# A change to a kernel

A Trainium2 kernel in raw Bass. Each change is traced through the code before it is run; then its result is given, and at the end why.

## The inputs

From the reference program:

~~~python
kernel_name = 'mk_sandwich_d2_jaxref_r8_a6b464'
~~~

The reference program's inputs, by name, type and shape:

~~~text
L0_attn_x: float32 [8, 256, 256]
L0_attn_Wq: float32 [256, 256]
L0_attn_Wk: float32 [256, 256]
L0_attn_Wv: float32 [256, 256]
L0_attn_Wo: float32 [256, 256]
L0_ffn_Wr: float32 [64, 256]
L0_ffn_router_bias: float32 [64]
L0_ffn_affinity: float32 [64, 4]
L0_ffn_te_W1: float32 [128, 256]
L0_ffn_te_b1: float32 [128]
L0_ffn_te_W2: float32 [4, 128]
L0_ffn_te_b2: float32 [4]
L0_ffn_Wg: float32 [64, 256, 64]
L0_ffn_Wu: float32 [64, 256, 64]
L0_ffn_Wd: float32 [64, 64, 256]
L0_ffn_Sg: float32 [2, 256, 256]
L0_ffn_Su: float32 [2, 256, 256]
L0_ffn_Sd: float32 [2, 256, 256]
L1_attn_Wq: float32 [128, 256]
L1_attn_Wk: float32 [128, 256]
L1_attn_Wv: float32 [256, 256]
L1_attn_Wog: float32 [256, 256]
L1_attn_Wig: float32 [8, 256]
L1_attn_big: float32 [8]
L1_attn_Wfg: float32 [8, 256]
L1_attn_bfg: float32 [8]
L1_attn_gamma: float32 [8, 32]
L1_attn_Wout: float32 [256, 256]
L1_ffn_w_gate: float32 [256, 1024]
L1_ffn_w_up: float32 [256, 1024]
L1_ffn_w_down: float32 [1024, 256]
~~~

## The kernel

This version passes the check below. Parts that the changes do not touch are left out, as marked.

~~~python
from contextlib import ExitStack
import numpy as np
import concourse.bass as bass
from concourse import mybir
ALU = mybir.AluOpType
ACT = mybir.ActivationFunctionType
AXX = mybir.AxisListType.X
F32 = mybir.dt.float32
F32R = mybir.dt.float32r
BF16 = mybir.dt.bfloat16
U32 = mybir.dt.uint32
P = 128
NB, T, D = 8, 256, 256
NT = NB * T // P
KC = D // P
NPASS = 2
NU = 2
NUNIT = NPASS * NU
H0, HD0 = 16, 16
H1, QK1, DV1 = 8, 16, 32
E, FE, TOPK, ND = 64, 64, 4, 4
NSH = 4
NJ = NSH
RING = 4
XB = 128
XPAIR = XB // 2
# ... lines 27 to 33 left out
class Chain:
    def __init__(self, eng, sem, base=0):
        self.eng, self.sem, self.base, self.n = eng, sem, base, 0
    def __call__(self, ins):
        self.n += 1
        ins.then_inc(self.sem, 1)
        self.eng.wait_ge(self.sem, self.base + self.n)
def build(nc, io, out):
    ctx = ExitStack()
    with ctx:
# ... lines 44 to 47 left out
        S = [ctx.enter_context(nc.psum_tensor(f"S{i}", [P, 512], F32)) for i in range(4)]
# ... lines 49 to 62 left out
        slots = sb("slots", [P, NT, TOPK], U32)
        wtop = sb("wtop", [P, NT, TOPK])
# ... lines 65 to 75 left out
            def view(shape, dt=F32):
                n = int(np.prod(shape[1:]))
                words = n if dt in (F32, U32) else (n + 1) // 2
                v = arena[0:shape[0], at[0]:at[0] + words]
                at[0] += words
                assert at[0] * 4 <= nbytes, (name, at[0] * 4)
                if dt != F32:
                    v = v.bitcast(dt)
                if len(shape) == 3:
                    v = v.rearrange("p (a b) -> p a b", b=shape[2])
                if len(shape) == 4:
                    v = v.rearrange("p (a b c) -> p a b c", b=shape[2], c=shape[3])
                return v
# ... lines 89 to 91 left out
        view, rewind = views("attn_w", 29 * 1024)
# ... lines 93 to 111 left out
        raw = sb("raw", [P, RING, BW])
# ... lines 113 to 136 left out
        view, rewind = views("work", 42 * 1024)
        xn = view([P, 2, D])
        xnT = view([P, KC, T])
        tmp = view([P, 2, D])
# ... lines 141 to 157 left out
        first_tile = dom.rearrange("p b e -> p (b e)").rearrange("p (e i) -> p e i", i=NT)
        top = view([P, NT, 8])
        topi = view([P, NT, 8], U32)
        topf = view([P, NT, 8])
        rmx = view([P, NT])
        rZ = view([P, NT])
        rS = view([P, NT])
        nblk = view([P, E])
        upto = view([P, E])
        slot0 = view([P, E])
        past = view([P, E])
        ebcol = view([P, 1])
# ... lines 170 to 178 stand in the diff
        view([P, 4, 512])
        tmp2 = view([P, 2, D])
        hb = view([P, 4, 512])
        ab = view([P, 4, 512])
        c1 = view([P, 1, 512], BF16)
        c2 = view([P, 2, 512], BF16)
        c3 = view([P, 3, 512], BF16)
        tallies = [view([P, 512], BF16) for _ in range(2)]
        rewind()
# ... lines 188 to 190 left out
        v1 = view([P, 2, H1, DV1 + 1])
# ... lines 192 to 199 left out
        ones1 = view([H1, T])
# ... lines 201 to 208 left out
        hT = view([P, KC, T])
        mu = view([P, 16])
        hv = view([P, 16])
        xn4 = view([P, 2, D])
        h1T = sb("h1T", [P, NB])
        tl = sb("tl", [NB, ND])
        tm = sb("tm", [NB, 1])
        td = sb("td", [NB, ND])
        names = """x_in w_a w_te w_raw0 w_raw1 w_raw2 w_raw3 w_ffn w_c pool_c const_done
            ln_mv ln_rs
            a_xn a_xt a_xtc a_qk a_q a_k a_vps a_v a_sc a_mx a_exp a_pt a_ptc a_pv a_ztc a_y
            a_wh a_wl a_xtl a_ztl a_norm a_yr a_xn2 a_x2t a_x2c a_xall a_xlo a_xm a_lg a_lgc
            t_h1 t_h1c t_lg t_sub t_exp t_td t_tT t_tx t_dom r_sub r_exp r_mask r_tot r_used r_slot r_ebc r_ebT r_eb r_w
            f_g f_u f_sg f_h f_hh f_hl f_wh f_wl f_blk f_rows
            z_in sh_o0 sh_o1 e_sc e_xt e_xc e_gu e_sg e_h e_dn e_y e_w0 e_w1 e_w2 e_w3 e_x0 e_x1 e_x2 e_x3
            e_o0 e_o1 e_o2 e_o3 m_in m_add
            c_xn c_xt c_xtc c_qk c_q c_k c_vog c_v c_eo c_gt c_tanh c_ef c_ls c_gates c_gT c_gcol c_em
            c_sd c_sc c_dec c_w c_pv c_hv c_hr c_ho c_hoT c_hoTc c_y c_xn4 c_x4t c_xhi c_xall c_ones
            d_g d_u d_sg d_h d_abs d_cmp d_hs d_hh d_hl d_dn d_x o_out
            turn_v turn_p turn_t ch0 chc0 cha chr chc chd chpa chpc chpd""".split()
        s = {n: sem(n) for n in names}
        xd = nc.dram_tensor("xd", (XB * P, D), F32, kind="Internal").ap()
        yd = nc.dram_tensor("yd", (XB * P, D), F32, kind="Internal").ap()
        shd = nc.dram_tensor("shd", (NT * P, D), F32, kind="Internal").ap()
        block = ctx.enter_context(nc.Block())
        def hold(eng, name):
            eng.sem_inc(s[name], 1)
# ... lines 236 to 240 left out
        def _(sp):
# ... lines 242 to 258 left out
            def shared_rows(p):
                for k in range(4):
                    sp.wait_ge(s["f_rows"], 4 * p + k + 1)
                    r0 = (8 * p + 2 * k) * P
                    sp.dma_start(shd[r0:r0 + 2 * P, :].rearrange("(t p) d -> p t d", p=P),
                                 shst[k % 2].rearrange("p (t d) -> p t d", d=D)).then_inc(s[f"sh_o{k % 2}"], 16)
            def expert_weights(i):
                if i >= RING:
                    sp.wait_ge(s["e_dn"], i - RING + 1)
                for b in range(2):
                    e = sp.value_load(ebrow[0:1, 2 * i + b:2 * i + b + 1], min_val=0, max_val=E - 1)
                    sp.dma_start(raw[:, i % RING, b * EW:(b + 1) * EW],
                                 io["experts"][bass.ds(e, 1)].squeeze(0)).then_inc(s[f"e_w{i % RING}"], 16)
            def expert_rows(i):
                sp.wait_ge(s["e_y"], i + 1)
                sp.dma_start(yd[i * 256:(i + 1) * 256, :].rearrange("(b p) d -> p b d", p=P),
                             ysb[:, i % RING].rearrange("p b h d -> p b (h d)")).then_inc(s[f"e_o{i % RING}"], 16)
            shared_rows(0)
            sp.wait_ge(s["f_wl"], NSH)
# ... lines 278 to 290 stand in the diff
                    sp.wait_ge(s["f_wl"], NSH + RING)
                sp.dma_start(raw[:], io["ffn"][half * RING:(half + 1) * RING].rearrange("n p w -> p n w")
                             ).then_inc(s["w_ffn"], 16)
            for u in range(NUNIT):
                sp.wait_ge(s["d_x"], u + 1)
                sp.dma_start(out[u * 512:(u + 1) * 512, :].rearrange("(n p) d -> p n d", p=P),
                             x_sb[:, 4 * u:4 * u + 4, :]).then_inc(s["o_out"], 16)
            sp.wait_ge(s["o_out"], 16 * NUNIT)
        @block.gpsimd
        def _(pool):
            ch = Chain(pool, s["pool_c"])
# ... lines 302 to 311 left out
            pool.iota(iop[:], [[0, 1]], base=0, channel_multiplier=1, allow_small_or_imprecise_dtypes=True)
            ch(pool.iota(iota[:], [[1, E]], base=0, channel_multiplier=0, allow_small_or_imprecise_dtypes=True))
            for m in (ident, identb):
                pool.affine_select(out=m[:], in_=m[:], compare_op=ALU.not_equal, fill=1.0, base=0,
                                   pattern=[[-1, P]], channel_multiplier=1)
            pool.affine_select(out=mask_ts[:], in_=mask_ts[:], compare_op=ALU.is_ge, fill=NEG, base=0,
                               pattern=[[-1, P]], channel_multiplier=1)
            pool.affine_select(out=mask_st[:], in_=mask_st[:], compare_op=ALU.is_ge, fill=NEG, base=0,
                               pattern=[[1, P]], channel_multiplier=-1)
            pool.affine_select(out=cumb[:], in_=cumb[:], compare_op=ALU.is_ge, fill=0.0, base=0,
                               pattern=[[-1, P]], channel_multiplier=1)
            ch(pool.affine_select(out=eye1[:], in_=eye1[:], compare_op=ALU.not_equal, fill=1.0, base=0,
                                  pattern=[[-1, H1]], channel_multiplier=1))
            pool.affine_select(out=eye1[:], in_=eye1[:], compare_op=ALU.not_equal, fill=1.0, base=-32,
# ... lines 326 to 331 left out
            with pool.Fori(0, 3 * NB) as e:
                ln_event(e, Chain(pool, s["chpa"], e))
            pool.wait_ge(s["z_in"], 128)
            pool.wait_ge(s["r_slot"], 1)
            for i in range(NT):
                for k in range(TOPK):
                    pool.indirect_dma_start(xd[:], bass.IndirectOffsetOnAxis(ap=slots[:, i, k:k + 1], axis=0),
                                            xn_all[:, i, :], None).then_inc(s["e_sc"], 16)
            pool.wait_ge(s["e_sc"], 16 * NT * TOPK)
            for i in range(XPAIR):
                if i >= RING:
                    pool.wait_ge(s["e_xt"], i - RING + 1)
                pool.dma_start(xg[:, i % RING], xd[i * 256:(i + 1) * 256, :].rearrange("(b p) d -> p b d", p=P)
# ... lines 345 to 359 stand in the diff
                    for k in range(TOPK):
                        pool.indirect_dma_start(gat[:, t, k, :], None, yd[:],
                                                bass.IndirectOffsetOnAxis(ap=slots[:, 2 * b + t, k:k + 1], axis=0)
                                                ).then_inc(s["m_in"], 16)
            def head_event(b, cp):
                pool.wait_ge(s["c_hv"], b + 1)
                hold(pool, "turn_p")
                cp(pool.tensor_scalar(hv, hv, 1.0 / DV1, HEAD_EPS, ALU.mult, ALU.add))
                pool.tensor_tensor(hv, hv, mhalf[:], ALU.pow).then_inc(s["c_hr"], 1)
            cp = Chain(pool, s["chpc"])
# ... lines 370 to 375 stand in the diff
                for k in range(4 if 0 < b < NB - 1 else 2):
                    ln_event(e + k, cp)
                if b + 2 < NB:
                    gathers(b + 2)
                head_event(b, cp)
            for k in range(2):
                ln_event(base + 4 * NB - 2 + k, cp)
            base += 4 * NB
            cp = Chain(pool, s["chpd"])
            for i in range(STEPS + 4):
# ... lines 386 to 391 left out
                if i < STEPS and u and n in (5, 6):
                    ln_event(base + 2 * (u - 1) + n - 5, cp)
            for k in range(2):
                ln_event(base + 2 * (NUNIT - 1) + k, cp)
        @block.scalar
        def _(act):
# ... lines 398 to 442 left out
            act.wait_ge(s["t_h1"], 1)
            act.wait_ge(s["w_te"], 96)
            act.activation(h1T[:], S[3][:, 0:NB], ACT.Gelu, bias=te_b1[:, 0:1], scale=1.0 / T).then_inc(s["t_h1c"], 1)
            def high_weights(j):
                act.wait_ge(s[f"w_raw{j}"], 16)
                act.activation(wpart[:, j, 0, :], raw[:, j, :], ACT.Copy).then_inc(s["f_wh"], 1)
            def experts(p):
                for n in range(NU * NJ):
                    j, m = n // NU, n % NU
                    act.wait_ge(s["f_g"], p * NU * NJ + n + 1)
                    if p * NU * NJ + n >= 2:
                        act.wait_ge(s["f_h"], p * NU * NJ + n - 1)
                    act.activation(sgl[m], S[m][:], ACT.Silu).then_inc(s["f_sg"], 1)
                    act.wait_ge(s["f_h"], p * NU * NJ + n + 1)
# ... lines 457 to 481 stand in the diff
                    expert_inputs(i + 1)
                act.wait_ge(s["e_gu"], i + 1)
# ... lines 484 to 489 stand in the diff
            def gate_functions(b):
                act.wait_ge(s["c_gt"], b + 1)
                act.activation(gi, T1[0:H1, 0:T], ACT.Tanh, bias=big15, scale=1.0 / CAP)
                act.activation(gf, T1[32:32 + H1, 0:T], ACT.Tanh, bias=bfg15, scale=1.0 / CAP).then_inc(s["c_tanh"], 1)
                act.wait_ge(s["c_tanh"], b + 1)
                act.activation(gf, gf, ACT.Exp, scale=-CAP).then_inc(s["c_ef"], 1)
                act.wait_ge(s["c_ef"], b + 1)
                act.activation(gls, gf, ACT.Ln, bias=1.0).then_inc(s["c_ls"], 1)
# ... lines 498 to 511 left out
            def last_high_weights(n):
                act.wait_ge(s["w_ffn"], 16 * (n // RING + 1))
                act.activation(lastw[:, n, 0, :], raw[:, n % RING, :], ACT.Copy).then_inc(s["f_wh"], 1)
            def mlstm(b, first, last):
                for h in range(H1):
                    if (first or last) and h % 2 == 0:
                        last_high_weights(h // 2 + (RING if last else 0))
# ... lines 519 to 570 left out
        def _(pe):
# ... lines 572 to 583 left out
            for n in ("a_xall", "c_xall"):
                pe.sem_inc(s[n], 1)
# ... lines 586 to 625 left out
            def prob_transposes(b, u, first):
# ... lines 627 to 629 left out
                elif not first:
# ... lines 631 to 702 left out
            last.then_inc(s["t_h1"], 1)
            def task_domains():
                pe.wait_ge(s["t_h1c"], 1)
                pe.matmul(S[1][0:NB, 0:ND], h1T[:], te2[:], start=True, stop=True).then_inc(s["t_lg"], 1)
                pe.wait_ge(s["t_td"], 1)
                pe.transpose(S[1][0:ND, 0:NB], td[:], ident[0:NB, 0:NB]).then_inc(s["t_tT"], 1)
                pe.wait_ge(s["t_tx"], 1)
                for i in range(NB):
                    last = pe.matmul(S[3][:, i * E:(i + 1) * E], tdx[:, i, :], aff[:], start=True, stop=True)
                last.then_inc(s["t_dom"], 1)
            def expert_counts(k):
                pe.wait_ge(s["r_mask"], 1)
                if k:
                    pe.wait_ge(s["r_used"], k)
                pe.matmul(S[3][:], (onesb, cumb)[k // 2][:],
                          maskb[:, 32 * (k % 2):32 * (k % 2) + 32, :].rearrange("p e i -> p (e i)"),
                          start=True, stop=True).then_inc(s["r_tot"], 1)
            def block_table():
                pe.wait_ge(s["r_ebc"], 1)
                pe.wait_ge(s["r_used"], 4)
                pe.transpose(S[3][0:1, 0:XB], ebcol, ident[:]).then_inc(s["r_ebT"], 1)
# ... lines 724 to 726 left out
            def gate_up(bank, which, w, tok):
                for c in range(KC):
                    o = (which * KC + c) * P
                    last = three(bank[:], lambda k: w[:, k, o:o + P], lambda k: xr[:, k, c, tok],
                                 c == 0, c == KC - 1)
                return last
            def rows_down(m, h, w, first, final):
                for t in range(4):
                    bank, o = ROWS[2 * m + t // 2], (t % 2) * D
# ... lines 736 to 742 stand in the diff
                    if m == 0 and p == 0:
                        pe.wait_ge(s["f_wh"], j + 1)
                        pe.wait_ge(s["f_wl"], j + 1)
                    if i >= 2:
                        pe.wait_ge(s["f_sg"], i - 1)
                    tok = slice(p * 1024 + m * 512, p * 1024 + (m + 1) * 512)
                    gate_up(S[m], 0, wpart[:, j], tok).then_inc(s["f_g"], 1)
                    if i:
                        pe.wait_ge(s["f_h"], i)
                    gate_up(S[2], 1, wpart[:, j], tok).then_inc(s["f_u"], 1)
                def down_unit(n):
# ... lines 754 to 775 stand in the diff
                if i >= 2:
                    pe.wait_ge(s["e_xc"], i - 1)
                for b in range(2):
                    for c in range(KC):
                        o = (b * KC + c) * P
                        last = pe.transpose(S[i % 2][:, o:o + P], xg[:, i % RING, b, c * P:(c + 1) * P], ident[:])
                last.then_inc(s["e_xt"], 1)
            def expert_gate_up(i):
                pe.wait_ge(s[f"e_w{i % RING}"], 32 * (i // RING + 1))
                pe.wait_ge(s["e_xc"], i + 1)
                if i >= 2:
                    pe.wait_ge(s["e_h"], i - 1)
                for b in range(2):
                    for c in range(KC):
                        o = b * EW + c * P
                        last = pe.matmul(S[2 + i % 2][:, b * P:(b + 1) * P], raw[:, i % RING, o:o + P],
                                         xT[:, i % 2, b, c, :], start=(c == 0), stop=(c == KC - 1))
                last.then_inc(s["e_gu"], 1)
            def expert_down(i):
                pe.wait_ge(s["e_h"], i + 1)
                if i >= 2:
                    pe.wait_ge(s["e_y"], i - 1)
                for b in range(2):
                    for half in range(2):
                        r0, o = 64 * half, b * EW + 2 * P
                        last = pe.matmul(Y[i % 2][:, half * 512 + b * P:half * 512 + (b + 1) * P],
# ... lines 802 to 809 stand in the diff
                if i + 1 < XPAIR:
                    expert_transposes(i + 1)
                expert_gate_up(i)
# ... lines 813 to 820 stand in the diff
            def gates(b):
                pe.wait_ge(s["c_xtc"], b + 1)
                for c in range(KC):
                    last = pe.matmul(T1[0:32 + H1, 0:T], wgates[:, c, :], xnT[:, c, :], start=(c == 0),
                                     stop=(c == KC - 1))
                last.then_inc(s["c_gt"], 1)
            def projections(b):
                for g in range(2):
                    for w, o in ((wq1, 0), (wk1, T)):
# ... lines 830 to 859 left out
            def values1(b, h):
# ... lines 861 to 863 left out
                pe.matmul(Z[:, o:o + 33], w[:, 0:128], v1[:, 0, h, :], start=True, stop=True)
                pe.matmul(O[:, o:o + 33], w[:, 128:256], v1[:, 0, h, :], start=True, stop=False)
                return pe.matmul(O[:, o:o + 33], w[:, 256:384], v1[:, 1, h, :], start=False, stop=True)
# ... lines 867 to 934 left out
        def _(dve):
            def ln_stats(srcs, event, ch):
                ln_moments(srcs, ch)
                dve.wait_ge(s["ln_rs"], event + 1)
            def ln_moments(srcs, ch):
                hold(dve, "turn_v")
                for t, src in enumerate(srcs):
                    last = dve.bn_stats(st[:, t, :], src)
                ch(last)
                hold(dve, "turn_v")
                for t in range(2):
                    last = dve.bn_aggr(mv[:, t, :], st[:, t, :])
                last.then_inc(s["ln_mv"], 1)
# ... lines 948 to 951 left out
            def tile(i):
                return x_sb[:, bass.ds(i, 1), :].squeeze(1)
            dve.wait_ge(s["x_in"], 16)
            def input_stats(b, ch):
                ln_moments([tile(2 * b + t) for t in range(2)], ch)
# ... lines 957 to 999 left out
            def output_stats(b, ch):
                dve.wait_ge(s["a_y"], b + 1)
                ln_moments([T1[:, t * D:(t + 1) * D] for t in range(2)], ch)
            def output_norm(b, ch):
                dve.wait_ge(s["ln_rs"], post_event(b) + 1)
                ch(ln_apply([tmp[:, t, :] for t in range(2)], [T1[:, t * D:(t + 1) * D] for t in range(2)]))
                dve.sem_inc(s["a_yr"], 1)
            def residual(b, ch):
                both = x_sb[:, bass.ds(2 * b, 2), :]
                ch(dve.tensor_tensor(both, both, tmp, ALU.add))
                ln_moments([tile(2 * b + t) for t in range(2)], ch)
# ... lines 1011 to 1028 left out
            def attention(b, first, last):
                ch = Chain(dve, s["cha"], A_LINKS(b))
# ... lines 1031 to 1060 left out
            ch = Chain(dve, s["ch0"])
# ... lines 1062 to 1076 left out
            ch = Chain(dve, s["cha"], A_LINKS(NB - 1) + n)
# ... lines 1078 to 1083 left out
            chr_ = Chain(dve, s["chr"])
            def task_softmax():
                dve.wait_ge(s["w_te"], 96)
                dve.wait_ge(s["t_lg"], 1)
                chr_(dve.tensor_tensor(tl[:], S[1][0:NB, 0:ND], te_b2[:], ALU.add))
                chr_(dve.tensor_reduce(tm[:], tl[:], AXX, ALU.max, negate=True))
                dve.tensor_scalar(tl[:], tl[:], tm[:, 0:1], None, ALU.add).then_inc(s["t_sub"], 1)
                dve.wait_ge(s["t_exp"], 1)
                chr_(dve.tensor_reduce(tm[:], td[:], AXX, ALU.add))
                chr_(dve.reciprocal(tm[:], tm[:]))
                dve.tensor_scalar(td[:], td[:], tm[:, 0:1], None, ALU.mult).then_inc(s["t_td"], 1)
                dve.wait_ge(s["t_tT"], 1)
                dve.tensor_copy(tdx, bc(S[1][0:ND, 0:NB].unsqueeze(2), [ND, NB, P])).then_inc(s["t_tx"], 1)
            def logits():
                dve.wait_ge(s["t_dom"], 1)
                chr_(dve.tensor_scalar(dom.rearrange("p b e -> p (b e)"), S[3][:], 0.5, None, ALU.mult))
                chr_(dve.tensor_tensor(lg.rearrange("p (b t) e -> p b t e", t=2),
                                       lg_all[:].rearrange("p (b t) e -> p b t e", t=2),
                                       bc(dom.unsqueeze(2), [P, NB, 2, E]), ALU.add))
                dve.tensor_tensor(rsel, lg, bc(rbias[:].unsqueeze(1), [P, NT, E]), ALU.add)
                chr_(dve.tensor_reduce(rmx, lg, AXX, ALU.max))
            def best_experts():
                for i in range(NT):
                    last = dve.max(top[:, i, :], rsel[:, i, :])
                chr_(last)
                for i in range(NT):
                    last = dve.max_index(topi[:, i, :], top[:, i, :], rsel[:, i, :])
                chr_(last)
                chr_(dve.tensor_copy(topf, topi))
                dve.tensor_tensor(lg, lg, bc(rmx.unsqueeze(2), [P, NT, E]), ALU.subtract).then_inc(s["r_sub"], 1)
            def mark_experts(ks):
                iob = bc(iota[:].unsqueeze(1), [P, NT, E])
                for k in ks:
                    dst = rmask if k == 0 else rsel
                    chr_(dve.tensor_tensor(dst, iob, bc(topf[:, :, k:k + 1], [P, NT, E]), ALU.is_equal))
                    if k == TOPK - 1:
                        dve.tensor_tensor(by_tile(maskb), rmask, rsel, ALU.add).then_inc(s["r_mask"], 1)
                    elif k:
                        chr_(dve.tensor_tensor(rmask, rmask, rsel, ALU.add))
            def combine_sums():
                dve.wait_ge(s["r_exp"], 1)
                dve.wait_ge(s["r_mask"], 1)
# ... lines 1126 to 1133 stand in the diff
                return a[:, 32 * k:32 * k + 32, :].rearrange("p e i -> p (e i)")
            def running_counts(k):
                dve.wait_ge(s["r_tot"], k + 1)
                dve.tensor_tensor_scan(half_experts(run, k), first_tile.rearrange("p e i -> p (e i)"), S[3][:], 0.0,
                                       ALU.mult, ALU.add).then_inc(s["r_used"], 1)
            def expert_blocks():
                dve.wait_ge(s["r_used"], 2)
                chr_(dve.memset(past, 1.0))
                chr_(dve.tensor_scalar(nblk, run[:, :, NT - 1], 1.0 / P, 63.5 / P, ALU.mult, ALU.add))
                chr_(dve.tensor_scalar(nblk, nblk, 8388608.0, None, ALU.add))
                chr_(dve.tensor_scalar(nblk, nblk, -8388608.0, None, ALU.add))
                chr_(dve.tensor_tensor_scan(upto, past, nblk, 0.0, ALU.mult, ALU.add))
                chr_(dve.tensor_tensor(slot0, upto, nblk, ALU.subtract))
                chr_(dve.tensor_scalar(slot0, slot0, float(P), 1.0, ALU.mult, ALU.add))
                chr_(dve.tensor_scalar(past, upto, iop[:, 0:1], None, ALU.is_le))
                chr_(dve.tensor_reduce(ebcol, past, AXX, ALU.add))
                dve.tensor_scalar(ebcol, ebcol, E - 1.0, None, ALU.min).then_inc(s["r_ebc"], 1)
            def ranks(k):
                dve.wait_ge(s["r_tot"], 3 + k)
                dve.tensor_tensor(half_experts(rank, k), half_experts(run, k), S[3][:], ALU.add).then_inc(s["r_used"], 1)
            def token_slots():
                dve.wait_ge(s["r_used"], 4)
                chr_(dve.tensor_tensor(rank, rank, bc(slot0.unsqueeze(2), [P, E, NT]), ALU.add))
                chr_(dve.tensor_tensor(rank, rank, maskb, ALU.mult))
                for i in range(NT):
                    last = dve.max(top[:, i, :], rank[:, :, i])
                chr_(last)
                dve.tensor_scalar(slots[:], top[:, :, 0:TOPK], -1.0, None, ALU.add).then_inc(s["r_slot"], 1)
            def slot_weights(k):
                chr_(dve.tensor_tensor(rmask, by_tile(rank), bc(top[:, :, k:k + 1], [P, NT, E]), ALU.is_equal))
                chr_(dve.tensor_tensor(rmask, rmask, comb, ALU.mult))
                last = dve.tensor_reduce(wtop[:, :, k:k + 1].squeeze(2), rmask, AXX, ALU.add)
                chr_(last)
            def block_table():
                dve.wait_ge(s["r_ebT"], 1)
                dve.tensor_copy(ebrow[:], S[3][0:1, 0:XB]).then_inc(s["r_eb"], 1)
            def combine_weights():
                chr_(dve.scalar_tensor_tensor(rS, rZ, 1e-8, rS, ALU.mult, ALU.add))
# ... lines 1172 to 1201 stand in the diff
                for k in range(TOPK):
                    for t in range(2):
                        last = dve.scalar_tensor_tensor(gat[:, t, TOPK, :], gat[:, t, k, :], wtop[:, 2 * b + t, k:k + 1],
                                                        gat[:, t, TOPK, :], ALU.mult, ALU.add)
# ... lines 1206 to 1212 stand in the diff
                ch(dve.tensor_tensor(rows, rows, tmp, ALU.add))
                dve.sem_inc(s["m_add"], 1)
            def low_weights(j):
                dve.wait_ge(s["f_wh"], j + 1)
# ... lines 1217 to 1223 stand in the diff
                    dve.wait_ge(s["f_sg"], i + 1)
                    dve.wait_ge(s["f_u"], i + 1)
                    dve.tensor_tensor(hf[m], sgl[m], S[2][:], ALU.mult).then_inc(s["f_h"], 1)
                    dve.wait_ge(s["f_hh"], i + 1)
# ... lines 1228 to 1234 stand in the diff
                    if i >= 2:
                        dve.wait_ge(s["e_dn"], i - 1)
                    for half in range(2):
                        last = dve.tensor_tensor(hx[64 * half:64 * half + 64, i % 2, :], sgx[64:128, i % 2, :],
                                                 S[2 + i % 2][64:128, 0:256], ALU.mult)
                    last.then_inc(s["e_h"], 1)
                if i:
                    dve.wait_ge(s["e_dn"], i)
                    if i - 1 >= RING:
                        dve.wait_ge(s[f"e_o{(i - 1) % RING}"], 16 * ((i - 1) // RING))
# ... lines 1245 to 1264 stand in the diff
            def scans(b, ch):
                dve.wait_ge(s["c_ls"], b + 1)
                dve.tensor_scalar(gi, gi, CAP, None, ALU.mult)
                ch(dve.tensor_scalar(gls, gls, -1.0, None, ALU.mult))
                dve.tensor_tensor_scan(gF, ones1, gls, 0.0, ALU.mult, ALU.add)
                ch(dve.tensor_tensor_scan(gm, gls, gi, 0.0, ALU.add, ALU.max))
            def gate_rows(b, ch):
                ch(dve.tensor_tensor(gAf, gF, gm, ALU.subtract))
                ch(dve.tensor_copy(gA[0:H1, :], gAf))
# ... lines 1274 to 1278 left out
            def key_value_copies(b):
# ... lines 1280 to 1284 left out
                dve.tensor_copy(v1[:, :, :, 0:DV1].rearrange("p t h e -> p (t h) e"),
# ... lines 1286 to 1293 left out
            def output_stats1(b, ch):
                dve.wait_ge(s["c_y"], b + 1)
                ln_moments([T0[:, t * D:(t + 1) * D] for t in range(2)], ch)
            def output_norm1(b, ch):
                dve.wait_ge(s["ln_rs"], post_event1(b) + 1)
                ch(ln_apply([tmp[:, t, :] for t in range(2)], [T0[:, t * D:(t + 1) * D] for t in range(2)]))
            def residual1(b, ch):
                res = x_sb[:, bass.ds(2 * b, 2), :]
                ch(dve.tensor_tensor(res, res, tmp, ALU.add))
                ln_moments([tile(2 * b + t) for t in range(2)], ch)
# ... lines 1304 to 1314 left out
            def last_low_weights(n):
                dve.wait_ge(s["f_wh"], NSH + n + 1)
                dve.tensor_tensor(lastw[:, n, 1, :], raw[:, n % RING, :], lastw[:, n, 0, :],
                                  ALU.subtract).then_inc(s["f_wl"], 1)
            def mlstm(b, ch, first, last):
                for h in range(H1):
# ... lines 1321 to 1323 left out
                    if (first or last) and h % 2 == 1:
                        last_low_weights(h // 2 + (RING if last else 0))
# ... lines 1326 to 1333 left out
                    if h == 3 and not last:
                        moe_sum(b + 1, ch)
                        moe_stats(b + 1, ch)
                    if h == 4 and not last:
                        moe_add(b + 1, ch)
                        input_stats1(b + 1, ch)
# ... lines 1340 to 1363 left out
                ch(dve.tensor_tensor(sq, hc, hc, ALU.mult))
                dve.tensor_reduce(hv, sqf, AXX, ALU.add).then_inc(s["c_hv"], 1)
                ch(dve.tensor_tensor(hc, hc, eo, ALU.mult))
                if not last:
                    scans(b + 1, ch)
                    gate_rows(b + 1, ch)
                dve.wait_ge(s["c_hr"], b + 1)
                dve.tensor_tensor(hnf, hcf, bc(hv.unsqueeze(2), [P, 16, DV1]), ALU.mult).then_inc(s["c_ho"], 1)
                if not last:
# ... lines 1373 to 1383 stand in the diff
            gate_columns(0)
            key_value_copies(0)
            for b in range(NB):
                mlstm(b, ch, b == 0, b == NB - 1)
            output_stats1(NB - 1, ch)
            output_norm1(NB - 1, ch)
            residual1(NB - 1, ch)
            final_input_norm(NB - 1)
            final_input_low(NB - 1)
            base += 4 * NB
            ch = Chain(dve, s["chd"])
# ... lines 1395 to 1418 left out
            def unit_stats(u, k):
# ... lines 1420 to 1422 left out
                ln_moments([bank[:, t * D:(t + 1) * D] for t in range(2)], ch)
            def unit_residual(u, k):
                bank, rows = ROWS[2 * (u % 2) + k], x_sb[:, 4 * u + 2 * k:4 * u + 2 * k + 2, :]
                dve.wait_ge(s["ln_rs"], base + 2 * u + k + 1)
                ch(ln_apply([tmp2[:, t, :] for t in range(2)], [bank[:, t * D:(t + 1) * D] for t in range(2)]))
                ch(dve.tensor_tensor(rows, rows, tmp2, ALU.add))
                if k:
                    dve.sem_inc(s["d_x"], 1)
# ... lines 1431 to 1458 left out
def _laid_out(a):
# ... lines 1460 to 1470 left out
    return {
# ... lines 1472 to 1479 left out
        "experts": np.concatenate([
# ... lines 1481 to 1504 left out
~~~

## The check

Each version is built for the chip and then run in the instruction-level simulator with its race detector on. The run must end, and the outputs must be finite and agree with the reference within bounds. A version can fail by a data race, a semaphore race, a deadlock, NaN or inf, wrong values, a read of memory that it has not written, or a refusal by the build. The simulator fills memory that was never written with NaN and refuses most reads of bytes that still belong to an earlier tile.

## Change 1, to the kernel above

~~~diff
--- before.py
+++ after.py
@@ -170,9 +170,12 @@
         shst = [view([P, 512]) for _ in range(2)]
         lg = lg_all[:]
         rewind()
-        ysb = view([P, RING, 2 * D]).rearrange("p n (b h d) -> p n b h d", b=2, h=2)
+        view([P, 4, 512])
         xg = view([P, RING, 2 * D]).rearrange("p n (b d) -> p n b d", b=2)
         xT = view([P, 2, 2 * D]).rearrange("p n (b c t) -> p n b c t", b=2, c=KC)
+        yflat = view([P, RING, 2 * D])
+        ysb = yflat.rearrange("p n (b h d) -> p n b h d", b=2, h=2)
+        tmp0 = yflat[:, 0, :].rearrange("p (t d) -> p t d", d=D)
         sgx = view([P, 2, 2 * P])
         hx = view([P, 2, 2 * P])
         rewind()
@@ -278,13 +281,13 @@
             sp.wait_ge(s["r_eb"], 1)
             for i in range(RING):
                 expert_weights(i)
-            shared_rows(1)
             for i in range(XPAIR):
                 if RING <= i + RING - 1 < XPAIR:
                     expert_weights(i + RING - 1)
                 if i:
                     expert_rows(i - 1)
             expert_rows(XPAIR - 1)
+            shared_rows(1)
             for half in range(2):
                 sp.wait_ge(s["e_dn"], XPAIR)
                 if half:
@@ -345,15 +348,13 @@
                                ).then_inc(s[f"e_x{i % RING}"], 16)
             for k in range(RING):
                 pool.wait_ge(s[f"e_o{k}"], 16 * (XPAIR // RING))
-            for k in range(2):
-                pool.wait_ge(s[f"sh_o{k}"], 16 * NPASS * 2)
-            pool.wait_ge(s["r_w"], 1)
-            pool.memset(v1, 1.0)
-            pool.memset(ones1, 1.0).then_inc(s["c_ones"], 1)
             base = 3 * NB
             def gathers(b):
                 if b:
                     pool.wait_ge(s["m_add"], b)
+                if b % (NB // 2) == 0:
+                    for k in range(2):
+                        pool.wait_ge(s[f"sh_o{k}"], 32 * (b // (NB // 2) + 1))
                 pool.dma_start(gat[:, :, TOPK, :], shd[b * T:(b + 1) * T, :].rearrange("(t p) d -> p t d", p=P)
                                ).then_inc(s["m_in"], 16)
                 for t in range(2):
@@ -370,6 +371,9 @@
             gathers(0)
             for k in range(2):
                 ln_event(base + k, cp)
+            pool.wait_ge(s["f_hl"], NPASS * NU * NJ)
+            pool.memset(v1, 1.0)
+            pool.memset(ones1, 1.0).then_inc(s["c_ones"], 1)
             gathers(1)
             for b in range(NB):
                 e = base + (4 * b if b else 2)
@@ -457,25 +461,27 @@
                     act.activation(hp[:, m, 0, :], hf[m], ACT.Copy).then_inc(s["f_hh"], 1)
                     if p == 0 and m == 0 and j + 1 < NSH:
                         high_weights(j + 1)
-                    if p == 0 and n == 3:
+                    if p == 0 and n == 0:
                         act.wait_ge(s["r_sub"], 1)
                         act.activation(comb, lg, ACT.Exp).then_inc(s["r_exp"], 1)
             high_weights(0)
             act.wait_ge(s["t_sub"], 1)
             act.activation(td[:], tl[:], ACT.Exp).then_inc(s["t_exp"], 1)
-            for p in range(NPASS):
-                experts(p)
+            def shared_rows(p):
                 act.wait_ge(s["f_blk"], (p + 1) * NJ)
                 for k, bank in enumerate((T0, T1, Z, O)):
                     if 4 * p + k >= 2:
                         act.wait_ge(s[f"sh_o{k % 2}"], 16 * ((4 * p + k) // 2))
                     act.activation(shst[k % 2], bank, ACT.Copy).then_inc(s["f_rows"], 1)
+            experts(0)
+            shared_rows(0)
             def expert_inputs(i):
                 act.wait_ge(s["e_xt"], i + 1)
                 if i >= 2:
                     act.wait_ge(s["e_gu"], i - 1)
                 act.activation(xT[:, i % 2], S[i % 2][:].rearrange("p (b c t) -> p b c t", b=2, c=KC), ACT.Copy
                                ).then_inc(s["e_xc"], 1)
+            act.wait_ge(s["r_w"], 1)
             expert_inputs(0)
             for i in range(XPAIR):
                 if i + 1 < XPAIR:
@@ -484,6 +490,8 @@
                 if i >= 2:
                     act.wait_ge(s["e_h"], i - 1)
                 act.activation(sgx[64:128, i % 2, :], S[2 + i % 2][0:64, 0:256], ACT.Silu).then_inc(s["e_sg"], 1)
+            experts(1)
+            shared_rows(1)
             def input_copy1(b):
                 act.wait_ge(s["c_xt"], b + 1)
                 act.activation(xnT, halves(T0), ACT.Copy).then_inc(s["c_xtc"], 1)
@@ -736,7 +744,7 @@
                     last = three(bank[:, o:o + D], lambda k: h(k)[:, t * P:(t + 1) * P], w,
                                  first and t % 2 == 0, final)
                 return last
-            for p in range(NPASS):
+            def shared_experts(p):
                 def unit(n):
                     j, m = n // NU, n % NU
                     i = p * NU * NJ + n
@@ -754,22 +762,22 @@
                     j, m = n // NU, n % NU
                     pe.wait_ge(s["f_hl"], p * NU * NJ + n + 1)
                     if p and j == 0:
-                        pe.wait_ge(s["f_rows"], (p - 1) * 4 + 2 * m + 2)
+                        pe.wait_ge(s["e_y"], XPAIR)
                     last = rows_down(m, lambda k: hp[:, m, k, :], lambda k: wpart[:, j, k, 2 * KC * P:BW],
                                      j == 0, j == NJ - 1)
                     if m == NU - 1:
                         last.then_inc(s["f_blk"], 1)
                 for n in range(NU * NJ):
                     unit(n)
-                    if p == 0 and n == 0:
-                        task_domains()
-                    if 5 <= p * NU * NJ + n <= 8:
-                        expert_counts(p * NU * NJ + n - 5)
-                    if p * NU * NJ + n == 9:
+                    if p == 0 and n < 4:
+                        expert_counts(n)
+                    if p == 0 and n == 4:
                         block_table()
                     if n:
                         down_unit(n - 1)
                 down_unit(NU * NJ - 1)
+            task_domains()
+            shared_experts(0)
             Y = (TT, ZO)
             def expert_transposes(i):
                 pe.wait_ge(s[f"e_x{i % RING}"], 16 * (i // RING + 1))
@@ -802,8 +810,9 @@
                                          hx[r0:r0 + 64, i % 2, b * P:(b + 1) * P], raw[r0:r0 + 64, i % RING, o:o + P],
                                          start=True, stop=True)
                 last.then_inc(s["e_dn"], 1)
-            pe.wait_ge(s["f_rows"], 4 * NPASS)
-            pe.wait_ge(s["f_sg"], NPASS * NU * NJ)
+            pe.wait_ge(s["f_rows"], 4)
+            pe.wait_ge(s["f_sg"], NU * NJ)
+            pe.wait_ge(s["f_h"], NU * NJ)
             pe.wait_ge(s["r_eb"], 1)
             expert_transposes(0)
             for i in range(XPAIR):
@@ -813,8 +822,10 @@
                 if i:
                     expert_down(i - 1)
             expert_down(XPAIR - 1)
+            pe.wait_ge(s["e_h"], XPAIR)
+            shared_experts(1)
             pe.wait_ge(s["w_c"], 144)
-            pe.wait_ge(s["e_y"], XPAIR)
+            pe.wait_ge(s["f_rows"], 4 * NPASS)
             def input_transposes1(b):
                 pe.wait_ge(s["c_xn"], b + 1)
                 transposes(xn, T0).then_inc(s["c_xt"], 1)
@@ -1126,8 +1137,6 @@
                 chr_(dve.tensor_reduce(rZ, comb, AXX, ALU.add))
                 chr_(dve.tensor_tensor(comb, comb, by_tile(maskb), ALU.mult))
                 chr_(dve.tensor_reduce(rS, comb, AXX, ALU.add))
-                chr_(dve.memset(first_tile, 1.0))
-                chr_(dve.memset(first_tile[:, :, 0:1], 0.0))
             def by_tile(a):
                 return a.rearrange("p e i -> p i e")
             def half_experts(a, k):
@@ -1172,30 +1181,25 @@
                 chr_(dve.reciprocal(rS, rS))
                 chr_(dve.tensor_tensor(comb, comb, bc(rS.unsqueeze(2), [P, NT, E]), ALU.mult))
             def router_step(n):
-                if n == 0:
-                    logits()
+                if n < 2:
+                    running_counts(n)
                 if n == 1:
-                    best_experts()
-                if n == 2:
-                    mark_experts((0, 1))
+                    expert_blocks()
+                if n in (2, 3):
+                    ranks(n - 2)
                 if n == 3:
-                    mark_experts((2, 3))
+                    token_slots()
                 if n == 4:
+                    block_table()
                     combine_sums()
-                if n in (5, 6):
-                    running_counts(n - 5)
+                if n == 5:
+                    combine_weights()
+                    slot_weights(0)
                 if n == 6:
-                    expert_blocks()
-                if n in (7, 8):
-                    ranks(n - 7)
-                if n == 8:
-                    token_slots()
-                if n == 9:
-                    block_table()
-                    combine_weights()
-                if 10 <= n < 10 + TOPK:
-                    slot_weights(n - 10)
-                if n == 10 + TOPK:
+                    slot_weights(1)
+                    slot_weights(2)
+                if n == 7:
+                    slot_weights(3)
                     dve.sem_inc(s["r_w"], 1)
             def moe_sum(b, ch):
                 dve.wait_ge(s["m_in"], 16 * 9 * (b + 1))
@@ -1206,7 +1210,7 @@
                     ch(last)
             def moe_stats(b, ch):
                 ln_moments([gat[:, t, TOPK, :] for t in range(2)], ch)
-            def moe_add(b, ch):
+            def moe_add(b, ch, tmp=tmp):
                 dve.wait_ge(s["ln_rs"], base + (4 * b - 2 if b else 0) + 1)
                 ch(ln_apply([tmp[:, t, :] for t in range(2)], [gat[:, t, TOPK, :] for t in range(2)]))
                 rows = x_sb[:, 2 * b:2 * b + 2, :]
@@ -1217,7 +1221,13 @@
                 dve.tensor_tensor(wpart[:, j, 1, :], raw[:, j, :], wpart[:, j, 0, :], ALU.subtract).then_inc(s["f_wl"], 1)
             low_weights(0)
             task_softmax()
-            for p in range(NPASS):
+            logits()
+            best_experts()
+            chr_(dve.memset(first_tile, 1.0))
+            chr_(dve.memset(first_tile[:, :, 0:1], 0.0))
+            mark_experts(range(TOPK))
+            base = 3 * NB
+            def shared_experts(p):
                 for n in range(NU * NJ):
                     j, m = n // NU, n % NU
                     i = p * NU * NJ + n
@@ -1228,7 +1238,17 @@
                     dve.tensor_tensor(hp[:, m, 1, :], hf[m], hp[:, m, 0, :], ALU.subtract).then_inc(s["f_hl"], 1)
                     if p == 0 and m == 0 and j + 1 < NSH:
                         low_weights(j + 1)
-                    router_step(i)
+                    if p == 0:
+                        router_step(n)
+                    elif n == 6:
+                        moe_sum(0, ch)
+                        moe_stats(0, ch)
+                        moe_add(0, ch, tmp0)
+                        input_stats1(0, ch)
+            def input_stats1(b, ch):
+                ln_moments([tile(2 * b + t) for t in range(2)], ch)
+            ch = Chain(dve, s["chc0"])
+            shared_experts(0)
             for i in range(XPAIR + 1):
                 if i < XPAIR:
                     dve.wait_ge(s["e_sg"], i + 1)
@@ -1245,20 +1265,17 @@
                     dve.tensor_copy(ysb[:, (i - 1) % RING].rearrange("p b h d -> p h b d"),
                                     (TT, ZO)[(i - 1) % 2][:].rearrange("p (h x) -> p h x", h=2)[:, :, 0:2 * P]
                                     .rearrange("p h (b d) -> p h b d", b=2)).then_inc(s["e_y"], 1)
-            ch = Chain(dve, s["chc0"])
+            shared_experts(1)
             dve.wait_ge(s["w_c"], 144)
             dve.wait_ge(s["c_ones"], 1)
             dve.tensor_scalar(big15, big, 1.0 / CAP, None, ALU.mult)
             dve.tensor_scalar(bfg15, bfg, 1.0 / CAP, None, ALU.mult)
             dve.tensor_copy(sel1, bc(eye1[:].unsqueeze(2), [P, H1, P]))
             ch(dve.tensor_copy(gA, bc(ident[:, 127:128], [P, T])))
-            base = 3 * NB
             def event1(b):
                 return base + (4 * b - 1 if b else 1)
             def post_event1(b):
                 return base + (4 * b + 4 if b < NB - 1 else 4 * b + 2)
-            def input_stats1(b, ch):
-                ln_moments([tile(2 * b + t) for t in range(2)], ch)
             def input_norm1(b):
                 dve.wait_ge(s["ln_rs"], event1(b) + 1)
                 ln_apply([xn[:, t, :] for t in range(2)], [tile(2 * b + t) for t in range(2)]).then_inc(s["c_xn"], 1)
@@ -1373,11 +1390,6 @@
                     gate_columns(b + 1)
                     key_value_copies(b + 1)
             ch = Chain(dve, s["chc"])
-            dve.wait_ge(s["r_w"], 1)
-            moe_sum(0, ch)
-            moe_stats(0, ch)
-            moe_add(0, ch)
-            input_stats1(0, ch)
             input_norm1(0)
             scans(0, ch)
             gate_rows(0, ch)
~~~

### Trace

1. Hunks in order.
- Views: 8 KiB pad at 0, `xg`, `xT`, `yflat`/`ysb`/`tmp0`, then `sgx`, `hx`.
- SP: `shared_rows(1)` moves behind the expert rows.
- Pool: the `sh_o`/`r_w` waits leave, `gathers` gains `sh_o` waits, and the `v1`/`ones1` memsets move behind `f_hl`.
- ACT: the exp moves to n=0, shared pass 1 follows the pair loop, and an `r_w` wait is new.
- PE: `task_domains` goes first, counts sit at n=0..3, the table at 4, and pass 1 follows the pairs.
- DVE: the router is rescheduled, `moe_*` for b=0 sits in pass 1 at n=6, and `base`, `ch` and `input_stats1` move up.

2. Space. Old offsets: `ysb` 0-8 KiB, `xg` 8-16, `xT` 16-20, `sgx` 20-22, `hx` 22-24. New: pad 0-8, `xg` 8-16, `xT` 16-20, `yflat` 20-28, `sgx` 28-30, `hx` 30-32. The limit is 42 KiB, so it fits. `xg` and `xT` have not moved. `tmp0` is 512 words viewed as [P,2,256], the shape of `tmp`.

3. Do names exist when used? `base = 3 * NB`, `input_stats1` and `ch = Chain(dve, s["chc0"])` all come before `shared_experts(0)` is called. `moe_add(..., tmp=tmp)` binds the outer view. No unbound name on the printed lines.

4. Router against PE, pass 0. PE `task_domains` waits `t_h1c`, `t_td`, `t_tx`; DVE runs `low_weights(0)` and `task_softmax`, and ACT supplies `t_exp` before `experts(0)`. `S[1]` is read by the copy that raises `t_tx`, and PE waits it before unit 1 writes S[1].
n=0: unit(0), then `expert_counts(0)` waits `r_mask`, raised by `mark_experts` before the DVE loop. `S[3]` was read by `logits`, earlier in the same chain.
DVE n=0 finishes `f_hl`, `low_weights(1)`, then `running_counts(0)` at `r_tot` 1. ACT n=0 raises `f_wh` 2 before waiting `r_sub`, already issued.
n=1: counts(1) needs `r_used` 1; DVE gives 2, then the blocks.
n=2: counts(2) needs 2 and ranks(0) needs `r_tot` 3.
n=3: counts(3) needs 3 and ranks(1) needs `r_tot` 4, then `r_slot`.
n=4: `block_table` on PE needs `r_ebc` and `r_used` 4; DVE waits `r_ebT`. No cycle.

5. Does `token_slots` read `maskb` before it lands, now that `combine_sums` with its `r_mask` wait runs later? The Trainium skill's VectorE page says the DRAIN does not make a same-engine read after write safe. Here PE waits `r_mask` before raising `r_tot`, and `ranks` waits `r_tot`. The order is transitive. `first_tile` overwrites `dom` after the chained read and is itself chained.

6. `combine_sums` now reads `maskb` after `r_slot`, while Pool may already load `xg` at 8-16 KiB. Is `maskb` there? Its view is in left-out lines, so this stays open. `comb`, `rmask`, `rank` and `top` were already used after `r_slot` beside `xg`. `xT` needs the router finished: `act.wait_ge(s["r_w"], 1)` stands before `expert_inputs(0)`, and ACT's later `sgx` writes follow it. `ysb` is written by DVE after its own chained router work.

7. PSUM at the first boundary. `expert_transposes(0)` writes S[0]: `f_sg` 8 covers the ACT reads. S[2] was read by DVE for `f_h`, now waited at 8. S[3]'s last reader is `r_eb`, waited. The T/Z/O banks are covered by `f_rows` 4. The PSUM page's same-bank collision warning is met by these semaphores.

8. Second boundary. Unit i=8 writes S[0]; the last `xT` copies were waited as `e_xc`. S[2] and S[3] are closed by `pe.wait_ge(s["e_h"], XPAIR)`, and DVE raises `e_h` only after `e_sg`. Unit i=8 also waits `f_sg` 7 and `f_h` 8, true already. Unit i=9 waits `f_sg` 8. `down_unit(0)` in pass 1 waits `e_y` 64, so the Y banks are drained. Before T0 is reused PE waits `f_rows` 8.

9. Stores. SP pass 0 gives each `sh_o` 32. ACT at 4p+k=4 waits `sh_o0` 32, at 5 `sh_o1` 32, at 6 `sh_o0` 48, at 7 `sh_o1` 48. SP reaches `shared_rows(1)` after `expert_rows(63)`, whose `e_y` 64 needs no pass 1 work. No loop.

10. Gathers. Pool waits each `e_o` at 256, then b=0 waits both `sh_o` at 32: rows 0-1023, batches 0-3, have landed. b=4 waits 64, for rows 1024-2047. Each wait is the full total of the issued DMAs, or ACT's slot reuse holds back later ones: pass 1 can push the count above 32 only after both earlier stores finished. DVE n=6 waits `m_in` 144; Pool needs nothing later from DVE for it. `moe_stats` and `input_stats1` give the two events Pool serves before waiting `f_hl` 16; DVE reaches n=7 after them. `gathers(1)` needs `m_add` 1, raised at n=6. No deadlock.

11. `tmp0` overwrites ysb slot 0. Could its store still read it? `m_in` follows all `e_o` totals, so no. It cannot touch data in the 0-8 KiB pad. Other `ysb` slots may be in flight when pass 1 starts; whether `sgl`, `hf` or `hp` touches 20-28 KiB lies in left-out lines. `x_sb` rows 0 and 1 change during pass 1, but PE reads `xr`; the aliasing of `xr` and `gat` is left out too.

12. Removed protection. `v1`, `ones1` and, through `c_ones`, DVE's `sel1` and `gA` no longer wait for the last `shst` store. They wait `f_hl` 16, which closes reads of `sgl` and `hf`, but not PE's last `hp` read nor the last `shst` read. Whether those bytes overlap is in left-out lines. `shst` pass 0 stores likewise run beside `ysb` and `sgx` at 20-30 KiB; `shst` comes last in its layout, but its offset is not printed. Open, not shown as a fault.

13. Values. Normalised weights are still chained: `combine_sums` at 4, `combine_weights` and slot 0 at 5, slots 1 and 2 at 6, slot 3 and `r_w` at 7. ACT's exp at n=0 precedes the `r_exp` wait. `wpart` was filled in pass 0 and is reused, as before; `raw` is freed after `f_wl` 4.

14. Weighing. Every printed semaphore count closes and no cycle appears. The riskiest new access is DVE's `tmp0` write over `ysb` inside pass 1, closed by `pool.wait_ge(s[f"e_o{k}"], 16 * (XPAIR // RING))` ahead of `gathers(0)`. The remaining risk is a race through an alias in unprinted views. The forecast is a pass.

Verdict before the run: it passes the check (chance of passing: 66 in 100).

### Result

The version passed the check. It also gave the right result on a Trainium2 chip.

## Why change 1 passed

A near version failed with a data race:

~~~text
RaceCondition: Single-core race (core 0)
WRITE(work) without proper synchronization with prior op READ(work) which is DVE instruction #1106, but this WRITE is only synchronized with DVE instructions through #1103.
Prior Instruction I-11588 : DVE TensorReduce wait:S[chr]>=47 out=[dt.float32@wtop_set+3:[[64, 128], [4, 16]]] in=[dt.float32@work_set+4096:[[10752, 128], [64, 16], [1, 64]]] op=AluOpType.add axis=AxisListType.X  update:S[chr]++1
Current Instruction I-3295 : ACT Activation wait:S[e_xt]>=1 out=[dt.float32@work_set+4096:[[10752, 128], [1, 512]]] in=[dt.float32@S0_set:[[512, 128], [1, 512]], 0, 1, 0] func=ActivationFunctionType.Copy  update:S[e_xc]++1
~~~

From that version to this one:

~~~diff
--- before.py
+++ after.py
@@ -222,5 +222,5 @@
             a_xn a_xt a_xtc a_qk a_q a_k a_vps a_v a_sc a_mx a_exp a_pt a_ptc a_pv a_ztc a_y
             a_wh a_wl a_xtl a_ztl a_norm a_yr a_xn2 a_x2t a_x2c a_xall a_xlo a_xm a_lg a_lgc
-            t_h1 t_h1c t_lg t_sub t_exp t_td t_tT t_tx t_dom r_sub r_exp r_mask r_tot r_used r_slot r_ebc r_ebT r_eb
+            t_h1 t_h1c t_lg t_sub t_exp t_td t_tT t_tx t_dom r_sub r_exp r_mask r_tot r_used r_slot r_ebc r_ebT r_eb r_w
             f_g f_u f_sg f_h f_hh f_hl f_wh f_wl f_blk f_rows
             z_in sh_o0 sh_o1 e_sc e_xt e_xc e_gu e_sg e_h e_dn e_y e_w0 e_w1 e_w2 e_w3 e_x0 e_x1 e_x2 e_x3
@@ -482,4 +482,5 @@
                 act.activation(xT[:, i % 2], S[i % 2][:].rearrange("p (b c t) -> p b c t", b=2, c=KC), ACT.Copy
                                ).then_inc(s["e_xc"], 1)
+            act.wait_ge(s["r_w"], 1)
             expert_inputs(0)
             for i in range(XPAIR):
@@ -1200,4 +1201,5 @@
                 if n == 7:
                     slot_weights(3)
+                    dve.sem_inc(s["r_w"], 1)
             def moe_sum(b, ch):
                 dve.wait_ge(s["m_in"], 16 * 9 * (b + 1))
~~~

The weak place is `xT`. ACT now copies the first expert rows into it right after pass 0, while DVE's last router work is issued at `n == 7`, after its final pass-0 `f_h` and `f_hl` increments. ACT's older waits, up to `f_h` 8 and `f_blk` 4, therefore cannot cover `slot_weights(3)`.

The near version's message names the pair. The DVE TensorReduce into `wtop_set+3` reads `work_set+4096`, which is `rmask` for k = 3. The ACT Copy from `S0_set` writes `work_set+4096`, which is `xT[:, 0]`. Word 4096 is byte 16 KiB, where `xT` starts.

That version lacked the name `r_w`, `act.wait_ge(s["r_w"], 1)` before `expert_inputs(0)`, and `dve.sem_inc(s["r_w"], 1)` after `slot_weights(3)`. The increment is sound because `chr_(last)` makes DVE wait for the reduce first.

In the kernel before change 1 `slot_weights(3)` ran at n = 13, chained before the `f_h` increments 15 and 16. ACT waited for `f_h` 16 in `experts(1)` before any `xT` copy.

The rule comes from the message and the code: a write needs a semaphore raised after another engine's last read of its bytes. The Trainium skill's architecture overview agrees that engines synchronise only through semaphores. The version also gave the right result on the chip; the near version on a chip is not run.

The trace in hindsight. Step 6 decided it: it said `xT` needs the router finished and quoted the `r_w` wait that the near version lacked. It did not place `rmask` at 16 KiB, which only the message shows. Step 14 ranked the `tmp0` write above it as the riskiest access; that write is closed too, by the `e_o` waits.



Steps 6, 11 and 12 left doubts on unprinted views: `maskb`, `sgl`, `hf`, `hp`, `xr`, `gat`, and the offset of `shst` against `v1` and `ones1`. The simulator pass shows no race there under its detector; the correct chip run adds right values, not proof for every schedule.

To carry over. When a change moves a consumer phase ahead of work that used to finish under a later wait, find the last read of each aliased scratch buffer and check that a semaphore raised after that read is waited on before the first new write.
